# A change to a kernel

A Trainium2 kernel in raw Bass. Each change is traced through the code before it is run; then its result is given, and at the end why.

## The inputs

The reference program's inputs, by name, type and shape:

~~~text
x: float32 [32, 64, 128]
ctx_1024: float32 [32, 1601, 128]
mask_BxS2_bk0: bool [32, 1601]
L0_xattn_ln_x_g: float32 [128]
L0_xattn_ln_x_b: float32 [128]
L0_xattn_ln_l_g: float32 [128]
L0_xattn_ln_l_b: float32 [128]
L0_xattn_Wq: float32 [128, 1024]
L0_xattn_Wkv: float32 [128, 2048]
L0_xattn_Wout: float32 [1024, 128]
L0_xattn_ln_o_g: float32 [128]
L0_xattn_ln_o_b: float32 [128]
L0_attn_Wq: float32 [128, 128]
L0_attn_bq: float32 [128]
L0_attn_Wk: float32 [128, 128]
L0_attn_bk: float32 [128]
L0_attn_Wv: float32 [128, 128]
L0_attn_bv: float32 [128]
L0_attn_Wo: float32 [128, 128]
L0_attn_bo: float32 [128]
L0_attn_slopes: float32 [16]
L0_ffn_clip_x: float32 [1]
L0_ffn_clip_down: float32 [1]
L0_ffn_w_gate: float32 [352, 128]
L0_ffn_w_up: float32 [352, 128]
L0_ffn_w_down: float32 [128, 352]
~~~

## The kernel

This version passes the check below. Parts that the changes do not touch are left out, as marked.

~~~python
from contextlib import ExitStack
import numpy as np
import concourse.bass as bass
from concourse import mybir
F32 = mybir.dt.float32
F16 = mybir.dt.float16
BF16 = mybir.dt.bfloat16
U8 = mybir.dt.uint8
I32 = mybir.dt.int32
ALU = mybir.AluOpType
ACT = mybir.ActivationFunctionType
AX = mybir.AxisListType
B, M, N, D, H, E = 32, 64, 1601, 128, 16, 64
HQ = H * M
PAIRS = B // 2
P = 128
HALF = HQ // 2
LAG = 2
RING = 4
SRING = 2
EPS = 1e-5
AH, AE = 16, 8
FF = 352
FC = [(0, 128), (128, 128), (256, 96)]
TOK = B * M
# ... lines 26 to 29 left out
class Plan:
    def __init__(self, first, at):
        self.FIRST, self.KEYS = first, N - first
        self.FULL = self.KEYS // P
# ... lines 34 to 40 stand in the diff
        self.JOB_MAX = self.JOB_THI + self.GROUPS
        self.JOB_TLO = self.JOB_MAX + 8 * self.PARTS
        self.JOB_MT = self.JOB_TLO + self.GROUPS
# ... lines 44 to 51 stand in the diff
        return [j for j, step in enumerate(self.at["Q"]) if step == t]
    def max_jobs(self, t):
        j0 = self.JOB_MAX + sum(u for w, u in self.at["MAX"].items() if w < t)
        return range(j0, j0 + self.at["MAX"].get(t, 0))
WHOLE = Plan(0, dict(
    STATS={0: (0, 5), 1: (5, 9), 2: (9, 13)}, AGGR=3, RSTD=4, XHAT=6, MASK=7,
    XLO={8: (0, 3), 9: (3, 6), 10: (6, 9), 11: (9, 11), 12: (11, 13)}, ONES=13,
# ... lines 59 to 73 stand in the diff
    with es:
        sb = lambda name, shape, dt: es.enter_context(nc.sbuf_tensor(name, shape, dt))
        def happened(value):
            return not isinstance(value, int) or value > 0
        s_a_hi = es.enter_context(nc.semaphore("a_hi"))
        s_amax_ready = es.enter_context(nc.semaphore("amax_ready"))
        s_consts = es.enter_context(nc.semaphore("consts"))
# ... lines 81 to 107 left out
        s_ident = es.enter_context(nc.semaphore("ident"))
# ... lines 109 to 111 left out
        s_in_lat = es.enter_context(nc.semaphore("in_lat"))
# ... lines 113 to 121 left out
        s_jobs_made = es.enter_context(nc.semaphore("jobs_made"))
        s_jobs_taken = es.enter_context(nc.semaphore("jobs_taken"))
        s_kexp_ready = es.enter_context(nc.semaphore("kexp_ready"))
        s_lat_loaded = es.enter_context(nc.semaphore("lat_loaded"))
        s_lat_moments = es.enter_context(nc.semaphore("lat_moments"))
        s_lat_rstd = es.enter_context(nc.semaphore("lat_rstd"))
        s_lat_stored = es.enter_context(nc.semaphore("lat_stored"))
        s_lat_ve = es.enter_context(nc.semaphore("lat_ve"))
        s_lhat_ready = es.enter_context(nc.semaphore("lhat_ready"))
        s_lnT_ready = es.enter_context(nc.semaphore("lnT_ready"))
        s_lt_ready = es.enter_context(nc.semaphore("lt_ready"))
        s_mask32_ready = es.enter_context(nc.semaphore("mask32_ready"))
# ... lines 134 to 155 left out
        s_scores_ready = es.enter_context(nc.semaphore("scores_ready"))
# ... lines 157 to 161 left out
        s_setup_dve = es.enter_context(nc.semaphore("setup_dve"))
        s_setup_made = es.enter_context(nc.semaphore("setup_made"))
# ... lines 164 to 167 left out
        s_smax_ready = es.enter_context(nc.semaphore("smax_ready"))
# ... lines 169 to 171 left out
        s_tsc_shifted = es.enter_context(nc.semaphore("tsc_shifted"))
        s_uc_copied = es.enter_context(nc.semaphore("uc_copied"))
        s_ul_copied = es.enter_context(nc.semaphore("ul_copied"))
        s_un_ready = es.enter_context(nc.semaphore("un_ready"))
        s_up_made = es.enter_context(nc.semaphore("up_made"))
        s_values_done = es.enter_context(nc.semaphore("values_done"))
# ... lines 178 to 192 left out
        s_ctx_loaded = [es.enter_context(nc.semaphore(f"ctx_loaded{k}")) for k in range(2)]
        lnT_dram = nc.dram_tensor("lnT_dram", [2, D, TOK], F16).ap()
        ltT_dram = nc.dram_tensor("ltT_dram", [2, D, TOK], F16).ap()
        lt_dram = nc.dram_tensor("lt_dram", [TOK, 2, D], F16).ap()
        den_dram = nc.dram_tensor("den_dram", [2, HQ], F32).ap()
        raw = sb("raw", [P, 2, WHOLE.CH, D], F32)
        xt_h = sb("xt_h", [P, 2, WHOLE.CH, D], F16)
        xt_l = sb("xt_l", [P, 2, WHOLE.CH, D], F16)
        xtT_h = sb("xtT_h", [P, 2, WHOLE.CH * P], F16)
        xtT_l = sb("xtT_l", [P, 2, WHOLE.CH * P], F16)
        qkc_h = sb("qkc_h", [P, 2, HQ], F16)
        qkc_l = sb("qkc_l", [P, 2, HQ], F16)
        qkl_h = sb("qkl_h", [P, HQ], F16)
        qkl_l = sb("qkl_l", [P, HQ], F16)
        mrow = sb("mrow", [1, HQ], F16)
# ... lines 208 to 210 left out
        maskbias = sb("maskbias", [P, 2, WHOLE.CH], F32)
        p32 = sb("p32", [P, RING, HALF], F32)
        p_h = sb("p_h", [P, RING, HALF], F16)
# ... lines 214 to 220 stand in the diff
        rstd = sb("rstd", [P, WHOLE.CH], F32)
        a_h = sb("a_h", [P, 2, H, D], F16)
        a_l = sb("a_l", [P, 2, H, D], F16)
        b_w = sb("b_w", [P, 2, H, D], F32)
# ... lines 225 to 241 left out
        fold_map = words(8192, 4, D)
        wout_sb = words(10240, 8, D)
        lat = words(11264, PAIRS, D)
# ... lines 245 to 251 stand in the diff
        fwd = words(11520, FF)
        diag = words(11872, D)
        lnT_all = x2_all[:, :, :].rearrange("p a b -> p (a b)").bitcast(F16).rearrange("p (a b) -> p a b", a=2)
# ... lines 255 to 258 left out
        un = words(6144, 2, H, 2 * M)
        kexp = words(10240, 2, AH, M)
        tsc = words(12288, AH, M)
# ... lines 262 to 273 left out
        onesrow = sb("onesrow", [1, WHOLE.CH * P], F16)
        nhalf = sb("nhalf", [P, PAIRS], F32)
        epsrow = sb("epsrow", [P, PAIRS], F32)
        zrow = sb("zrow", [P, 1], F32)
        magic = sb("magic", [P, 1], F32)
        rows = {k: sb(f"row_{k}", [P, D], F32) for k in ("go", "bo", "abo", "abv")}
# ... lines 280 to 288 left out
        early = sb("early", [P, 2], F32)
# ... lines 290 to 315 left out
        sst = sb("sst", [P, PAIRS, 6], F32)
        smv = sb("smv", [P, PAIRS, 2], F32)
        sve = sb("sve", [P, PAIRS], F32)
        srs = sb("srs", [P, PAIRS], F32)
        smax = sb("smax", [P, AH], F32)
        sden = sb("sden", [P, 8, 2], F32)
        cx = sb("cx", [P, D], F32)
# ... lines 323 to 330 stand in the diff
        def setup_done(kind, k):
            q = SETUP.index((kind, k))
            who = LAST[kind]
            return {"act": s_setup_act, "dve": s_setup_dve}[who], sum(LAST[j] == who for j, _ in SETUP[:q + 1])
        def setup_bank(kind, k):
            return bank[SETUP.index((kind, k)) % 8]
        def setup_made(kind, k):
            return SETUP.index((kind, k)) + 1
        def head_of(hg, c):
            return 2 * (4 * (hg // 2) + c) + hg % 2
        def heads_of(t, k):
            cl, hg = divmod(k, 4)
            return t[:, cl, 8 * (hg // 2) + hg % 2:8 * (hg // 2) + 8:2, :]
        by_head = lambda bk: bk[:, :].rearrange("p (h d) -> p h d", h=4)
# ... lines 345 to 353 left out
        def slot_of(plan, k, t):
            return (k * plan.STEPS + t) % RING
# ... lines 356 to 359 left out
        def drain_pairs(plan, tail):
# ... lines 361 to 367 left out
        @block.sync
        def _(sp):
# ... lines 370 to 382 stand in the diff
                sp.wait_ge(s_jobs_taken, n * plan.JOBS + plan.JOBS)
                sp.dma_start(mrow[0:1, :], mT[:, :]).then_inc(s_shift_loaded, 16)
                sp.dma_start(qkc_h[127:128, par, :], mT[:, :]).then_inc(s_shift_loaded, 16)
            def den_rows(b, par):
                sp.wait_ge(s_ul_copied, 2 * b + 2)
                sp.wait_ge(s_uc_copied, 2 * b + 2)
# ... lines 389 to 482 left out
        def _(pool):
# ... lines 484 to 503 left out
            g.memset(onesrow[:, :], 1.0)
            g.memset(xt_l[:, :, :, 127:128], 0.0)
            g.memset(vblk[:, :, :, :], 0.0).then_inc(s_pool_c, 1)
# ... lines 507 to 513 stand in the diff
                g.tensor_tensor(sve[:, :], smv[:, :, 1], epsrow[:, :], ALU.add).then_inc(s_lat_ve, 1)
                pool.wait_ge(s_lat_ve, r + 1)
                g.tensor_tensor(srs[:, :], sve[:, :], nhalf[:, :], ALU.pow).then_inc(s_lat_rstd, 1)
            masked, count = setup_done("mask", WHOLE)
            pool.wait_ge(masked, count)
            def prep(plan, n, par, t):
                at, CH = plan.at, plan.CH
                if t == at["RSTD"]:
                    pool.wait_ge(s_ctx_moments, n + 1)
                    g.tensor_tensor(ve[:, 0:CH], mv[:, 0:CH, 1], epsrow[:, 0:CH], ALU.add).then_inc(s_ctx_ve, 1)
                    pool.wait_ge(s_ctx_ve, n + 1)
                    g.tensor_tensor(rstd[:, 0:CH], ve[:, 0:CH], nhalf[:, 0:CH], ALU.pow).then_inc(s_ctx_rstd, 1)
                if t == at["MASK"]:
                    pool.wait_ge(s_xt_hi_ready, n + 1)
                    g.tensor_copy(xt_h[:, par, 0:CH, 127:128], maskT16[plan][:, bass.ds(n, 1), :].rearrange("p o c -> p c o")).then_inc(s_mask_col, 1)
                    g.tensor_copy(maskbias[:, par, 0:CH], maskT32[plan][:, bass.ds(n, 1), :].rearrange("p o c -> p (o c)")).then_inc(s_maskbias_ready, 1)
# ... lines 530 to 534 left out
                if t == at["ONES"]:
                    pool.wait_ge(s_jobs_made, n * plan.JOBS + plan.JOB_THI + plan.GROUPS)
                    g.tensor_tensor(xt_h[:, par, 0:CH, 127], ones[:, 0:CH], ones[:, 0:CH], ALU.mult).then_inc(s_ones_col, 1)
# ... lines 538 to 544 stand in the diff
                at = plan.at
                if s in (at["P0"], at["P1"]):
                    r = (at["P0"], at["P1"]).index(s)
                    pool.wait_ge(s_moments_a, p * 2 + r + 1)
                    g.tensor_tensor(sve[:, r:r + 1], smv[:, r:r + 1, 1], epsrow[:, 0:1], ALU.add).then_inc(s_ve_a, 1)
                    pool.wait_ge(s_ve_a, p * 2 + r + 1)
                    g.tensor_tensor(srs[:, r:r + 1], sve[:, r:r + 1], nhalf[:, 0:1], ALU.pow).then_inc(s_rstd_a, 1)
                if s in at["KEXP"]:
                    k = at["KEXP"].index(s)
                    pool.wait_ge(s_qk_ready, p + 1)
                    if happened(2 * p):
# ... lines 556 to 564 stand in the diff
                    pool.wait_ge(s_ve_b, p + 1)
                    g.tensor_tensor(srs[:, 2:3], sve[:, 2:3], nhalf[:, 0:1], ALU.pow).then_inc(s_rstd_b, 1)
# ... lines 567 to 588 left out
        def _(act):
# ... lines 590 to 597 left out
            for kind, k in SETUP:
                bk = setup_bank(kind, k)
                if kind in ("wq", "wk", "wv"):
                    act.wait_ge(s_setup_made, setup_made(kind, k))
                    dst = wqT if kind == "wq" else (wkF if kind == "wk" else wvF)[k // 2]
# ... lines 603 to 616 left out
            def late_weights(s):
# ... lines 618 to 620 left out
                if s == LATE["awT"]:
                    act.wait_ge(s_late_made, 1)
                    a.activation(awT[:, :, :].rearrange("p k d -> p (k d)"), abank[0][:, :], ACT.Copy).then_inc(s_late_act, 1)
            def prep(plan, n, par, t):
                for j in plan.query_jobs(t):
                    act.wait_ge(s_jobs_made, n * plan.JOBS + plan.JOB_Q + j + 1)
                    col = slice(HALF * (j % 2), HALF * (j % 2) + HALF)
                    if j < 2:
# ... lines 629 to 649 stand in the diff
                a.activation(p_h[0:r, slot, :], p32[0:r, slot, :], ACT.Copy).then_inc(s_probs_hi_ready, 1)
            def copy_context_part(plan, b, h):
                act.wait_ge(s_values_done, b * plan.STEPS + plan.STEPS - 1 + h)
                if happened(b):
# ... lines 654 to 660 stand in the diff
            def tail(plan, p, s):
                at = plan.at
                if s == at["XHT_OUT"]:
                    act.wait_ge(s_attn_a, p * 3 + 2)
                    a.activation(xhT[:, :], abank[0][:, 0:P], ACT.Copy).then_inc(s_xhT_ready, 1)
                if s == at["QKV_OUT"]:
# ... lines 667 to 670 left out
                    a.activation(kT[:, :], abank[0][:, P:2 * P], ACT.Identity, bias=cols["bk"][:, :]).then_inc(s_qk_ready, 1)
# ... lines 672 to 679 left out
                if s == at["CXT_OUT"]:
                    act.wait_ge(s_attn_b, p * 7 + 6)
                    a.activation(cxT[:, :], abank[1][:, 0:P], ACT.Copy).then_inc(s_cxT_ready, 1)
            def attention(plan):
                for t in range(plan.STEPS):
                    prep(plan, 0, 0, t)
                def body(i, since, last):
                    for s in range(2 * plan.STEPS):
                        k, t = divmod(s, plan.STEPS)
                        b = i * 2 + k
                        probs(plan, i, k, t)
# ... lines 691 to 698 stand in the diff
                        if not since:
                            late_weights(s)
# ... lines 701 to 733 left out
        def _(pe):
            mm = nc.tensor.matmul
# ... lines 736 to 738 left out
            for q, (kind, k) in enumerate(SETUP):
# ... lines 740 to 754 left out
                if kind == "early":
                    pe.wait_ge(s_early_max, 1)
                    op = nc.tensor.transpose(bk[0:1, 0:B], early[0:B, 0:1], ident[0:B, 0:B])
                if kind == "mask":
# ... lines 759 to 766 stand in the diff
                    for c in range(4):
                        op = nc.tensor.transpose(bk[:, c * P:c * P + P], lat[:, 4 * k + c, :], ident[:, :])
                if kind == "ltT":
# ... lines 770 to 772 left out
                if kind in ("A", "B"):
                    cl, hg = divmod(k, 4)
# ... lines 775 to 811 left out
            def job(plan, n, par, j):
                bk, JOBS = jbank[j % 2], plan.JOBS
# ... lines 814 to 816 left out
                if j < plan.JOB_THI:
                    if j == 0:
                        pe.wait_ge(s_lnT_loaded, 16 * n + 16)
                    cl, hf = divmod(j, 2)
                    for h in range(8):
                        col, hh = slice(h * M, h * M + M), 8 * hf + h
# ... lines 823 to 825 left out
                elif j < plan.JOB_MAX or plan.JOB_TLO <= j < plan.JOB_MT:
# ... lines 827 to 832 left out
                    src = xt_h if hi else xt_l
                    c0 = 8 * ((j - plan.JOB_THI) if hi else (j - plan.JOB_TLO))
                    for c in range(c0, min(c0 + 8, plan.CH)):
                        op = nc.tensor.transpose(bk[:, :].bitcast(F16)[:, (c - c0) * P:(c - c0) * P + P], src[:, par, c, :], ident16[:, :])
                elif j < plan.JOB_TLO:
                    hq_tile, part = divmod(j - plan.JOB_MAX, plan.PARTS)
# ... lines 839 to 845 stand in the diff
                    else:
                        rest = plan.KEYS - 512 * part
# ... lines 848 to 852 left out
                op.then_inc(s_jobs_made, 1)
            def prep(plan, n, par, t):
# ... lines 855 to 862 left out
                if t == at["TLO"]:
                    for m in range(plan.GROUPS):
                        job(plan, n, par, plan.JOB_TLO + m)
                if t == at["MT"]:
# ... lines 867 to 909 stand in the diff
                if s in at["PROJ"]:
                    q = at["PROJ"].index(s)
                    if q == 0:
# ... lines 913 to 922 stand in the diff
                    nc.tensor.transpose(abank[0][:, 0:P], xh[:, :], ident[:, :]).then_inc(s_attn_a, 1)
                if s == at["QKV"]:
# ... lines 925 to 931 left out
                if s in at["SC"]:
                    hf = at["SC"].index(s)
# ... lines 934 to 1029 left out
        def _(dve):
            v = nc.vector
            def link(op):
                link.count += 1
# ... lines 1034 to 1044 stand in the diff
            for m, (gain, k) in enumerate((("gx", 0), ("gl", 1), ("gx", 0), ("gl", 1))):
                op = v.tensor_scalar(fold_map[:, m, :], ident[:, :], cols[gain][:, :], fold_col[:, k:k + 1], ALU.mult, ALU.subtract)
            link(op)
# ... lines 1048 to 1081 stand in the diff
                        dve.wait_ge(s_lnT_ready, 2 * k - 2)
                    v.tensor_scalar(lnT32[:, k % 2, :], bk[:, :], cols["gl"][:, :], cols["bl"][:, :], ALU.mult, ALU.add).then_inc(s_setup_dve, 1)
                    dve.wait_ge(s_lnT_ready, 2 * k + 1)
                    op = v.tensor_tensor(lnT_all[:, 1, 512 * k:512 * k + 512], lnT32[:, k % 2, :], lnT_all[:, 0, 512 * k:512 * k + 512], ALU.subtract)
                    op.then_inc(s_lnT_ready, 1)
# ... lines 1087 to 1095 stand in the diff
                link(v.tensor_scalar(tmp, tmp, MAGIC, QMAX, ALU.subtract, ALU.min))
                return v.tensor_scalar(dst, tmp, -QMAX - 1.0, None, ALU.max)
            def late_weights(s):
# ... lines 1099 to 1126 left out
                if s in LATE["fwT"]:
                    k = LATE["fwT"].index(s)
                    dve.wait_ge(s_late_made, 2 + k)
                    v.tensor_copy(fwT[:, k, :], abank[1 - k][:, :].bitcast(BF16)[:, 0:FF]).then_inc(s_late_dve, 1)
                if s == LATE["fwdT"]:
                    dve.wait_ge(s_late_made, 4)
                    v.tensor_copy(fwdT[:, 0:2, :].rearrange("p c d -> p (c d)"), abank[1][:, :].bitcast(BF16)[:, 0:2 * P])
                    v.tensor_copy(fwdT[0:96, 2, :], abank[1][0:96, :].bitcast(BF16)[:, 2 * P:3 * P]).then_inc(s_late_dve, 1)
                if s == LATE["wdrow"]:
                    dve.wait_ge(s_late_made, 5)
                    v.tensor_copy(wdrow[:, :], abank[0][:, 0:D]).then_inc(s_late_dve, 1)
            def prep(plan, n, par, t):
# ... lines 1139 to 1145 stand in the diff
                        v.bn_stats(st[:, c, :], raw[:, par, c, :])
                if t == at["AGGR"]:
                    dve.drain()
# ... lines 1149 to 1151 left out
                if t == at["XHAT"]:
# ... lines 1153 to 1157 left out
                    if happened((n - 1) * plan.STEPS):
                        dve.wait_ge(s_values_done, (n - 1) * plan.STEPS)
                    v.tensor_copy(xt_h[:, par, 0:CH, 0:127], raw[:, par, 0:CH, 0:127]).then_inc(s_xt_hi_ready, 1)
                for j in plan.query_jobs(t):
                    dve.wait_ge(s_jobs_made, n * JOBS + plan.JOB_Q + j + 1)
                    dve.wait_ge(s_qk_hi, 4 * n + j + 1)
                    col = slice(HALF * (j % 2), HALF * (j % 2) + HALF)
                    if j < 2:
                        op = v.scalar_tensor_tensor(qkc_l[:, par, col], jbank[j % 2][:, :], ident[:, 127:128], qkc_h[:, par, col], ALU.add, ALU.subtract)
                    else:
                        op = v.tensor_tensor(qkl_l[:, col], jbank[j % 2][:, :], qkl_h[:, col], ALU.subtract)
                    op.then_inc(s_jobs_taken, 1)
                if t in (at["THI_OUT"], at["TLO"]):
                    dst, j0 = (xtT_h, plan.JOB_THI) if t == at["THI_OUT"] else (xtT_l, plan.JOB_TLO)
                    for m in range(plan.GROUPS):
                        dve.wait_ge(s_jobs_made, n * JOBS + j0 + m + 1)
                        n_of = min(8, CH - 8 * m) * P
                        v.tensor_copy(dst[:, par, 8 * m * P:8 * m * P + n_of], jbank[(j0 + m) % 2][:, :].bitcast(F16)[:, 0:n_of]).then_inc(s_jobs_taken, 1)
                for j in plan.max_jobs(t):
                    dve.wait_ge(s_jobs_made, n * JOBS + j + 1)
                    hq_tile, part = divmod(j - plan.JOB_MAX, plan.PARTS)
                    width = 512 if part < plan.PARTS - 1 else plan.KEYS - 512 * part + M
                    v.tensor_reduce(mx[:, hq_tile, part:part + 1], jbank[j % 2][:, 0:width], AX.X, ALU.max).then_inc(s_jobs_taken, 1)
                if t == max(at["MAX"]):
                    dve.wait_ge(s_jobs_taken, n * JOBS + plan.JOB_TLO)
                    v.tensor_reduce(negm[:, :], mx[:, :, 0:plan.PARTS], AX.X, ALU.max, negate=True).then_inc(s_negm_ready, 1)
                if t == at["MT"]:
                    dve.wait_ge(s_jobs_made, n * JOBS + plan.JOB_MT + 1)
# ... lines 1186 to 1196 stand in the diff
                if t == plan.at["RDEN"]:
                    dve.wait_ge(s_den_col, 32 * b + 32)
                    if happened(b):
# ... lines 1200 to 1217 left out
            def tail(plan, p, s):
# ... lines 1219 to 1238 left out
                if s == at["VBLK"]:
                    v.tensor_tensor(x1b[:, :], x1[:, :], rows["abo"][:, :], ALU.add)
                    dve.wait_ge(s_qk_ready, p + 1)
                    for half in range(2):
                        rws = slice(64 * half, 64 * half + 64)
                        for k in range(2):
                            src = abank[0][rws, (2 + k) * P:(3 + k) * P].rearrange("p (a b e) -> p a b e", b=2, e=AE)[:, :, half, :]
# ... lines 1246 to 1248 left out
                if s in at["ALIBI"]:
                    hf = at["ALIBI"].index(s)
                    dve.wait_ge(s_attn_b, p * 7 + 1 + hf)
                    v.scalar_tensor_tensor(tsc[:, 8 * hf:8 * hf + 8, :], abank[1][:, :].rearrange("p (h k) -> p h k", k=M), AE ** -0.5,
                                           alibi[:, 8 * hf:8 * hf + 8, :], ALU.mult, ALU.add).then_inc(s_self_scores, 1)
# ... lines 1254 to 1259 stand in the diff
                    v.reciprocal(sden[:, :, :].unsqueeze(3), src[:, :, :, AE:AE + 1]).then_inc(s_sden_ready, 1)
                    dve.wait_ge(s_sden_ready, p + 1)
                    v.tensor_tensor(cx[:, :].rearrange("p (a b e) -> p a b e", b=2, e=AE), src[:, :, :, 0:AE],
                                    sden[:, :, :].unsqueeze(3).to_broadcast([P, 8, 2, AE]), ALU.mult).then_inc(s_cx_ready, 1)
                if s == at["X2"]:
                    dve.wait_ge(s_attn_b, p * 7 + 7)
                    v.tensor_tensor(x2[:, :], abank[1][:, 0:D], x1b[:, :], ALU.add).then_inc(s_x2_ready, 1)
# ... lines 1267 to 1365 left out
~~~

## The check

Each version is built for the chip and then run in the instruction-level simulator with its race detector on. The run must end, and the outputs must be finite and agree with the reference within bounds. A version can fail by a data race, a semaphore race, a deadlock, NaN or inf, wrong values, a read of memory that it has not written, or a refusal by the build. The simulator fills memory that was never written with NaN and refuses most reads of bytes that still belong to an earlier tile. The race detector takes semaphore waits and drains, with what follows from them, as order. Queue order serves between TensorE's matmuls and transposes, except in the row-tile case below; on another engine it does not order a compute instruction's write after an earlier compute instruction's read, whatever the distance. It also counts as data races, when nothing orders them, two engines on one PSUM bank and 32-partition quadrant, reads included; two matmuls from different row tiles of one tiling mode into one bank and quadrant; and two Pool instructions in which different Q7 cores both read or both write the same 16 partitions, the cores being counted from each operand's start partition. A wait on an engine's compute instruction covers its earlier compute instructions. Most reads of SBUF or PSUM bytes last written under another tensor's name are refused, padding included.

## Change 1, to the kernel above

~~~diff
--- before.py
+++ after.py
@@ -34,7 +34,13 @@
         self.TAIL = self.KEYS - self.FULL * P
         self.CH = self.FULL + 1
         self.TILES = self.CH + 1
-        self.STEPS = 2 * self.TILES
+        self.PAIRED = self.TAIL <= 64
+        self.CTX_DMAS = 3 if self.PAIRED else 2
+        self.LAT = 1 if self.PAIRED else 2
+        self.steps = []
+        for tile in range(self.TILES):
+            self.steps += [(tile, None)] if self.PAIRED and tile < 2 else [(tile, 0), (tile, 1)]
+        self.STEPS = len(self.steps)
         self.GROUPS = -(-self.CH // 8)
         self.PARTS = self.KEYS // 512 + 1
         self.JOB_Q, self.JOB_THI = 0, 4
@@ -44,8 +50,9 @@
         self.JOBS = self.JOB_MT + 1
         self.at = at
         self.POOL_LO = [t for t in range(self.STEPS) if t not in at["DVE_LO"]]
-    def rows(self, tile):
-        return M if tile == 0 else self.TAIL if tile == 1 else P
+    def rows(self, t):
+        tile, half = self.steps[t]
+        return P if half is None or tile > 1 else (M, self.TAIL)[tile]
     def chunk(self, tile):
         return self.CH - 1 if tile == 1 else tile - 2
     def query_jobs(self, t):
@@ -59,15 +66,15 @@
     Q=[2, 3, 4, 5], THI=8, THI_OUT=9, MAX={**{t: 3 for t in range(11, 21)}, 21: 2}, TLO=22, MT=24,
     DVE_LO=[4, 5, 6, 7], RDEN=8, UN=12,
     PROJ=[14, 15, 16, 17], M0=19, P0=19, X1=21, M1=22, P1=23, XH=24, XHT=25, XHT_OUT=26, QKV=27, QKV_OUT=28,
-    VBLK=29, KEXP=[30, 31], SC=[34, 36], ALIBI=[35, 37], SHIFT=38, EXP=40, PT=[41, 43], PT_OUT=[42, 44],
+    VBLK=29, KEXP=[30, 31], SC=[34, 36], ALIBI=[35, 37], EXP=40, PT=[41, 43], PT_OUT=[42, 44],
     PV=45, CX=47, CXT=48, CXT_OUT=49, WO=50, X2=51, P2=51, XF=53))
 WINDOW = Plan(N - 448, dict(
     STATS={0: (0, 4)}, AGGR=0, RSTD=0, XHAT=1, MASK=1, XLO={2: (0, 4)}, ONES=3,
-    Q=[0, 0, 1, 1], THI=2, THI_OUT=2, MAX={3: 3, 4: 3, 5: 2}, TLO=6, MT=6,
-    DVE_LO=[1, 9], RDEN=5, UN=9,
-    PROJ=[10, 11, 12, 13], M0=14, P0=15, X1=16, M1=16, P1=17, XH=18, XHT=19, XHT_OUT=19, QKV=20, QKV_OUT=20,
-    VBLK=21, KEXP=[21, 22], SC=[24, 26], ALIBI=[25, 27], SHIFT=29, EXP=30, PT=[31, 32], PT_OUT=[31, 32],
-    PV=33, CX=34, CXT=35, CXT_OUT=35, WO=36, X2=37, P2=38, XF=39))
+    Q=[0, 0, 1, 1], THI=2, THI_OUT=2, MAX={3: 3, 4: 3, 5: 2}, TLO=5, MT=5,
+    DVE_LO=[1, 7], RDEN=3, UN=6,
+    PROJ=[7, 8], M0=9, P0=10, X1=11, M1=11, P1=12, XH=13, XHT=14, XHT_OUT=14, QKV=15, QKV_OUT=15,
+    VBLK=16, KEXP=[16, 17], SC=[18, 20], ALIBI=[19, 21], EXP=22, PT=[23, 24], PT_OUT=[23, 24],
+    PV=25, CX=26, CXT=27, CXT_OUT=27, WO=28, X2=29, P2=30, XF=31))
 def program(nc, x, ctx, mask, lnx_g, lnx_b, lnl_g, lnl_b, wq, wkv, wout, lno_g, lno_b,
             a_wq, a_bq, a_wk, a_bk, a_wv, a_bv, a_wo, a_bo, slopes, clip_x, clip_d, w_gate, w_up, w_down, out):
     es = ExitStack()
@@ -214,7 +221,7 @@
         p_l = sb("p_l", [P, RING, HALF], F16)
         lnT = sb("lnT", [P, 2, M], F16)
         ltT = sb("ltT", [P, 2, 2, M], F16)
-        lt = sb("lt", [M, 2, 2, D], F16)
+        lt = sb("lt", [P, 2, 2, D], F16)
         st = sb("st", [P, WHOLE.CH, 6], F32)
         mv = sb("mv", [P, WHOLE.CH, 2], F32)
         ve = sb("ve", [P, WHOLE.CH], F32)
@@ -245,7 +252,7 @@
         lt_hi = words(13312, 1024).bitcast(F16).rearrange("p (a b) -> p a b", a=PAIRS)
         lt_lo = xtT_l[:, :, :].rearrange("p a b -> p (a b)")[:, 0:2048].rearrange("p (a b) -> p a b", a=PAIRS)
         lnT32 = xtT_h[:, :, :].rearrange("p a b -> p (a b)").bitcast(F32)[:, 0:1024].rearrange("p (a b) -> p a b", a=2)
-        mask32 = p32[0:B, :, :].rearrange("p a b -> p (a b)")[:, 0:N]
+        mask32 = p32[0:B, :, :].rearrange("p a b -> p (a b)")[:, 0:N + M]
         mask8 = qkl_l[:, :].bitcast(U8)[0:B, 0:N]
         fw = words(10240, 768).rearrange("p (g c n) -> p g c n", g=2, c=3)
         aw = words(11008, 4, D)
@@ -323,8 +330,8 @@
         cxT = sb("cxT", [P, D], F32)
         bank = [es.enter_context(nc.psum_tensor(f"bank{k}", [P, 512], F32)) for k in range(8)]
         ubank, sbank, jbank, abank = bank[0:2], bank[2:4], bank[4:6], bank[6:8]
-        SETUP = ([("wq", 0), ("wq", 1), ("early", 0)] + [("wk", k) for k in range(4)] + [("wv", k) for k in range(4)]
-                 + [("B", k) for k in range(8)] + [("A", k) for k in range(8)]
+        SETUP = ([("wq", 0), ("wq", 1), ("early", 0)] + [("wk", k) for k in range(4)] + [("A", k) for k in range(8)]
+                 + [("wv", k) for k in range(4)] + [("B", k) for k in range(8)]
                  + [("lnT", k) for k in range(4)] + [("mask", WINDOW), ("mask", WHOLE)] + [("ltT", k) for k in range(4)])
         LAST = {"wq": "act", "wk": "act", "wv": "act", "B": "act", "ltT": "act",
                 "early": "dve", "A": "dve", "mask": "dve", "lnT": "dve"}
@@ -370,13 +377,15 @@
             def load_ctx(plan, b, par):
                 mid = plan.FIRST + plan.FULL * P
                 sp.dma_start(raw[:, par, 0:plan.FULL, :], ctx[bass.ds(b, 1), plan.FIRST:mid, :].rearrange("o (p c) d -> (o p) c d", c=plan.FULL)).then_inc(s_ctx_loaded[par], 16)
-                sp.dma_start(raw[0:plan.TAIL, par, plan.FULL, :], ctx[bass.ds(b, 1), mid:N, :].rearrange("o p d -> (o p) d")).then_inc(s_ctx_loaded[par], 16)
+                for half in range(2 if plan.PAIRED else 1):
+                    sp.dma_start(raw[M * half:M * half + plan.TAIL, par, plan.FULL, :], ctx[bass.ds(b, 1), mid:N, :].rearrange("o p d -> (o p) d")).then_inc(s_ctx_loaded[par], 16)
             def load_queries(n):
                 sp.dma_start(lnT[:, :, :], lnT_dram[:, :, bass.ds(n * M, M)].rearrange("s d q -> d s q")).then_inc(s_lnT_loaded, 16)
             def load_latents(n, par):
                 cols_of = bass.ds(n * M, M)
                 sp.dma_start(ltT[:, par, :, :], ltT_dram[:, :, cols_of].rearrange("s d q -> d s q")).then_inc(s_lat_loaded, 16)
-                sp.dma_start(lt[:, par, :, :], lt_dram[cols_of, :, :]).then_inc(s_lat_loaded, 16)
+                for half in range(2):
+                    sp.dma_start(lt[M * half:M * half + M, par, :, :], lt_dram[cols_of, :, :]).then_inc(s_lat_loaded, 16)
             def load_rows(plan, n, par):
                 sp.wait_ge(s_jobs_made, n * plan.JOBS + plan.JOB_TLO)
                 sp.dma_start(xtT_h[127:128, par, 0:plan.CH * P], onesrow[:, 0:plan.CH * P]).then_inc(s_shift_loaded, 16)
@@ -507,7 +516,6 @@
             for plan in (WHOLE, WINDOW):
                 g.memset(maskT16[plan][:, :, :], 0.0)
                 g.memset(maskT32[plan][:, :, :], 0.0)
-            g.memset(early[:, :], 0.0)
             g.memset(hmax[:, :], 0.0).then_inc(s_consts, 1)
             for r in range(2):
                 pool.wait_ge(s_lat_moments, r + 1)
@@ -538,7 +546,7 @@
             def rest(plan, i, k, t):
                 if t in plan.at["DVE_LO"]:
                     return
-                gg, r, slot = (i * 2 + k) * plan.STEPS + t, plan.rows(t // 2), slot_of(plan, k, t)
+                gg, r, slot = (i * 2 + k) * plan.STEPS + t, plan.rows(t), slot_of(plan, k, t)
                 pool.wait_ge(s_probs_hi_ready, gg + 1)
                 g.tensor_tensor(p_l[0:r, slot, :], p32[0:r, slot, :], p_h[0:r, slot, :], ALU.subtract).then_inc(s_probs_lo_pool, 1)
             def tail(plan, p, s):
@@ -556,9 +564,6 @@
                         pool.wait_ge(s_self_scores, 2 * p)
                     g.tensor_tensor(kexp[:, k, :, :], kT[:, k * M:k * M + M].unsqueeze(1).to_broadcast([P, AH, M]),
                                     blockmask[:, :].unsqueeze(2).to_broadcast([P, AH, M]), ALU.mult).then_inc(s_kexp_ready, 1)
-                if s == at["SHIFT"]:
-                    pool.wait_ge(s_smax_ready, p + 1)
-                    g.tensor_tensor(tsc[:, :, :], tsc[:, :, :], smax[:, :].unsqueeze(2).to_broadcast([P, AH, M]), ALU.subtract).then_inc(s_tsc_shifted, 1)
                 if s == at["P2"]:
                     pool.wait_ge(s_moments_b, p + 1)
                     g.tensor_tensor(sve[:, 2:3], smv[:, 2:3, 1], epsrow[:, 0:1], ALU.add).then_inc(s_ve_b, 1)
@@ -629,21 +634,21 @@
                         a.activation(qkc_h[:, par, col], jbank[j % 2][:, :], ACT.Identity, bias=ident[:, 127:128]).then_inc(s_qk_hi, 1)
                     else:
                         if j == 2 and happened(n):
-                            act.wait_ge(s_scores_ready, (n - 1) * plan.STEPS + 2)
+                            act.wait_ge(s_scores_ready, (n - 1) * plan.STEPS + plan.LAT)
                         a.activation(qkl_h[:, col], jbank[j % 2][:, :], ACT.Copy).then_inc(s_qk_hi, 1)
             def probs(plan, i, k, t):
                 b = i * 2 + k
-                gg, tile, r, slot = b * plan.STEPS + t, t // 2, plan.rows(t // 2), slot_of(plan, k, t)
+                gg, tile, r, slot = b * plan.STEPS + t, plan.steps[t][0], plan.rows(t), slot_of(plan, k, t)
                 act.wait_ge(s_scores_ready, gg + 1)
                 formed, count = rest_done(plan, b, t, RING)
                 if happened(count):
                     act.wait_ge(formed, count)
-                if t == 2:
+                if t == plan.LAT:
                     act.wait_ge(s_maskbias_ready, b + 1)
                 bias = zrow[0:r, :] if tile == 0 else maskbias[0:r, k, plan.chunk(tile):plan.chunk(tile) + 1]
                 a.activation(p32[0:r, slot, :], sbank[t % SRING][0:r, :], ACT.Exp, bias=bias).then_inc(s_probs_ready, 1)
             def heads(plan, i, k, t):
-                gg, r, slot = (i * 2 + k) * plan.STEPS + t, plan.rows(t // 2), slot_of(plan, k, t)
+                gg, r, slot = (i * 2 + k) * plan.STEPS + t, plan.rows(t), slot_of(plan, k, t)
                 act.wait_ge(s_probs_ready, gg + 1)
                 if happened(gg - RING + 1):
                     act.wait_ge(s_values_done, gg - RING + 1)
@@ -654,7 +659,7 @@
                     act.wait_ge(s_un_ready, b)
                 a.activation(u_c[:, HALF * h:HALF * h + HALF], ubank[h][:, :], ACT.Copy).then_inc(s_uc_copied, 1)
             def copy_latents_part(plan, b, k, h):
-                act.wait_ge(s_values_done, b * plan.STEPS + h + 1)
+                act.wait_ge(s_values_done, b * plan.STEPS + min(h + 1, plan.LAT))
                 if happened(b - 1):
                     act.wait_ge(s_un_ready, b - 1)
                 a.activation(u_l[:, k, HALF * h:HALF * h + HALF], ubank[h][:, :], ACT.Copy).then_inc(s_ul_copied, 1)
@@ -691,8 +696,9 @@
                         heads(plan, i, k, t)
                         if t in (LAG - 2, LAG - 1) and (since or k == 1):
                             copy_context_part(plan, b - 1, t - LAG + 2)
-                        if t in (LAG, LAG + 1):
-                            copy_latents_part(plan, b, k, t - LAG)
+                        for h in range(2):
+                            if t == LAG + min(h, plan.LAT - 1):
+                                copy_latents_part(plan, b, k, h)
                         if not (last and k == 1):
                             prep(plan, b + 1, 1 - k, t)
                         background(plan, i, since, s, tail)
@@ -759,8 +765,8 @@
                     pe.wait_ge(s_mask32_ready, 1)
                     mid = k.FIRST + k.FULL * P
                     for c in range(k.CH):
-                        src = mask32[:, k.FIRST + c:mid:k.FULL] if c < k.FULL else mask32[:, mid:N]
-                        n = P if c < k.FULL else k.TAIL
+                        n = P if c < k.FULL or k.PAIRED else k.TAIL
+                        src = mask32[:, k.FIRST + c:mid:k.FULL] if c < k.FULL else mask32[:, mid:mid + n]
                         op = nc.tensor.transpose(bk[0:n, c * B:c * B + B], src, ident[0:B, 0:B])
                 if kind == "lnT":
                     pe.wait_ge(s_lhat_ready, 2)
@@ -839,7 +845,7 @@
                     if j == plan.JOB_MAX:
                         pe.wait_ge(s_qk_hi, 4 * n + 4)
                         pe.wait_ge(s_jobs_taken, n * JOBS + plan.JOB_MAX)
-                        pe.wait_ge(s_lat_loaded, 32 * n + 32)
+                        pe.wait_ge(s_lat_loaded, 48 * n + 48)
                     col = slice(hq_tile * P, hq_tile * P + P)
                     if part < plan.PARTS - 1:
                         op = mm(bk[:, :], qkc_h[:, par, col], xtT_h[:, par, 512 * part:512 * part + 512], start=True, stop=True)
@@ -867,43 +873,52 @@
                     job(plan, n, par, plan.JOB_MT)
             def scores(plan, i, k, t):
                 b = i * 2 + k
-                gg, tile, hf = b * plan.STEPS + t, t // 2, t % 2
-                r, bk = plan.rows(tile), sbank[t % SRING]
+                gg, (tile, half) = b * plan.STEPS + t, plan.steps[t]
+                bk = sbank[t % SRING]
                 if t == 0:
                     pe.wait_ge(s_jobs_taken, b * plan.JOBS + plan.JOBS)
                     pe.wait_ge(s_shift_loaded, 48 * b + 48)
                 if happened(gg - SRING + 1):
                     pe.wait_ge(s_probs_ready, gg - SRING + 1)
-                col = slice(HALF * hf, HALF * hf + HALF)
+                r = M if half is None else plan.rows(t)
+                parts = [(bk[r * hf:r * hf + r, :] if half is None else bk[0:r, :], slice(HALF * hf, HALF * hf + HALF))
+                         for hf in ((0, 1) if half is None else (half,))]
                 if tile == 0:
-                    mm(bk[0:r, :], ltT[:, k, 0, :], qkl_h[:, col], start=True, stop=False)
-                    mm(bk[0:r, :], ltT[:, k, 0, :], qkl_l[:, col], start=False, stop=False)
-                    mm(bk[0:r, :], ltT[:, k, 1, :], qkl_h[:, col], start=False, stop=False)
-                    op = mm(bk[0:r, :], onesrow[0:1, 0:r], mrow[0:1, col], start=False, stop=True)
+                    keys_h, keys_l, q_h, q_l = ltT[:, k, 0, :], ltT[:, k, 1, :], qkl_h, qkl_l
                 else:
                     at = slice(plan.chunk(tile) * P, plan.chunk(tile) * P + r)
-                    mm(bk[0:r, :], xtT_h[:, k, at], qkc_h[:, k, col], start=True, stop=False)
-                    mm(bk[0:r, :], xtT_h[:, k, at], qkc_l[:, k, col], start=False, stop=False)
-                    op = mm(bk[0:r, :], xtT_l[:, k, at], qkc_h[:, k, col], start=False, stop=True)
+                    keys_h, keys_l, q_h, q_l = xtT_h[:, k, at], xtT_l[:, k, at], qkc_h[:, k, :], qkc_l[:, k, :]
+                for dst, col in parts:
+                    op = mm(dst, keys_h, q_h[:, col], start=True, stop=False)
+                for dst, col in parts:
+                    op = mm(dst, keys_h, q_l[:, col], start=False, stop=False)
+                for dst, col in parts:
+                    op = mm(dst, keys_l, q_h[:, col], start=False, stop=tile > 0)
+                if tile == 0:
+                    for dst, col in parts:
+                        op = mm(dst, onesrow[0:1, 0:r], mrow[0:1, col], start=False, stop=True)
                 op.then_inc(s_scores_ready, 1)
             def values(plan, b, k, t):
-                tile, hf = t // 2, t % 2
-                r, slot, bk = plan.rows(tile), slot_of(plan, k, t), ubank[t % 2]
+                tile, half = plan.steps[t]
+                slot = slot_of(plan, k, t)
                 formed, count = rest_done(plan, b, t, 0)
                 pe.wait_ge(formed, count)
-                if tile == 0:
-                    if happened(2 * b - 1 + hf):
-                        pe.wait_ge(s_uc_copied, 2 * b - 1 + hf)
-                    v_h, v_l = lt[:, k, 0, :], lt[:, k, 1, :]
-                else:
-                    c = plan.chunk(tile)
-                    v_h, v_l = xt_h[0:r, k, c, :], xt_l[0:r, k, c, :]
+                halves = (0, 1) if half is None else (half,)
+                if tile == 0 and happened(2 * b - 1 + max(halves)):
+                    pe.wait_ge(s_uc_copied, 2 * b - 1 + max(halves))
                 if tile == 1:
-                    pe.wait_ge(s_ul_copied, 2 * b + hf + 1)
+                    pe.wait_ge(s_ul_copied, 2 * b + max(halves) + 1)
                     pe.wait_ge(s_ones_col, b + 1)
-                mm(bk[:, :], v_h, p_h[0:r, slot, :], start=tile < 2, stop=False)
-                mm(bk[:, :], v_l, p_h[0:r, slot, :], start=False, stop=False)
-                op = mm(bk[:, :], v_h, p_l[0:r, slot, :], start=False, stop=tile in (0, plan.TILES - 1))
+                r = M if half is None else plan.rows(t)
+                parts = [(ubank[hf], slice(r * hf, r * hf + r) if half is None else slice(0, r)) for hf in halves]
+                c = plan.chunk(tile)
+                v_h, v_l = (lt[:, k, 0, :], lt[:, k, 1, :]) if tile == 0 else (xt_h[:, k, c, :], xt_l[:, k, c, :])
+                for bk, at in parts:
+                    mm(bk[:, :], v_h[at, :], p_h[at, slot, :], start=tile < 2, stop=False)
+                for bk, at in parts:
+                    mm(bk[:, :], v_l[at, :], p_h[at, slot, :], start=False, stop=False)
+                for bk, at in parts:
+                    op = mm(bk[:, :], v_h[at, :], p_l[at, slot, :], start=False, stop=tile in (0, plan.TILES - 1))
                 op.then_inc(s_values_done, 1)
             def tail(plan, p, s):
                 at = plan.at
@@ -913,10 +928,11 @@
                         pe.wait_ge(s_un_ready, 2 * p + 2)
                         if happened(p):
                             pe.wait_ge(s_vblk_ready, p)
-                    for m in range(8 * q, 8 * q + 8):
+                    share = 2 * H // len(at["PROJ"])
+                    for m in range(share * q, share * q + share):
                         cl, h = divmod(m, H)
-                        op = mm(abank[0][:, 0:D], un[:, cl, h, :], b_w[:, cl, h, :], start=m == 0, stop=m == 31)
-                    if q == 3:
+                        op = mm(abank[0][:, 0:D], un[:, cl, h, :], b_w[:, cl, h, :], start=m == 0, stop=m == 2 * H - 1)
+                    if s == at["PROJ"][-1]:
                         op.then_inc(s_attn_a, 1)
                 if s == at["XHT"]:
                     pe.wait_ge(s_xh_ready, p + 1)
@@ -1034,11 +1050,25 @@
                 op.then_inc(s_dve_link, 1)
                 dve.wait_ge(s_dve_link, link.count)
             link.count = 0
+            dve.wait_ge(s_in_lat, 16)
+            def lat_moments():
+                for c in range(PAIRS):
+                    op = v.bn_stats(sst[:, c, :], lat[:, c, :])
+                link(op)
+                for c in range(PAIRS):
+                    op = v.bn_aggr(smv[:, c, :], sst[:, c, :])
+                op.then_inc(s_lat_moments, 1)
+            def lat_centred():
+                for c in range(PAIRS):
+                    op = v.tensor_scalar(lat[:, c, :], lat[:, c, :], smv[:, c, 0:1], srs[:, c:c + 1], ALU.subtract, ALU.mult)
+                return op
+            lat_moments()
             dve.wait_ge(s_in_small, 5 * 16)
-            dve.wait_ge(s_consts, 1)
-            v.tensor_copy(mask32[:, :], mask8[:, :]).then_inc(s_mask32_ready, 1)
+            v.tensor_copy(mask32[:, N:N + M], mask8[:, N - M:N])
+            v.tensor_copy(mask32[:, 0:N], mask8[:, :]).then_inc(s_mask32_ready, 1)
             dve.wait_ge(s_mask32_ready, 1)
             v.tensor_reduce(early[0:B, 0:1], mask32[:, 0:WINDOW.FIRST], AX.X, ALU.max).then_inc(s_early_max, 1)
+            dve.wait_ge(s_ident, 1)
             v.tensor_tensor(fold_col[:, 0:1], cols["gx"][:, :], ident[:, 127:128], ALU.mult)
             v.tensor_tensor(fold_col[:, 1:2], cols["gl"][:, :], ident[:, 127:128], ALU.mult)
             link(v.tensor_tensor(fold_col[:, 2:3], cols["bl"][:, :], cols["bx"][:, :], ALU.subtract))
@@ -1048,34 +1078,27 @@
             for m, shift in ((1, fold_col[:, 2:3]), (2, cols["bx"][:, :]), (3, cols["bl"][:, :])):
                 op = v.tensor_copy(fold_map[:, m, 127:128], shift)
             op.then_inc(s_maps_ready, 1)
+            dve.wait_ge(s_lat_rstd, 1)
+            lat_centred().then_inc(s_lhat_ready, 1)
+            dve.wait_ge(s_lhat_ready, 1)
+            lat_moments()
             dve.wait_ge(s_setup_made, setup_made("early", 0))
             link(v.tensor_reduce(early[0:1, 1:2], setup_bank("early", 0)[0:1, 0:B], AX.X, ALU.max))
             link(v.tensor_copy(early_flag[0:1, :], early[0:1, 1:2]))
             v.memset(lt_hi[:, :, 127:128], 1.0).then_inc(s_early_ready, 1)
             v.memset(lt_lo[:, :, 127:128], 0.0).then_inc(s_setup_dve, 1)
-            for r in range(2):
-                if r == 0:
-                    dve.wait_ge(s_in_lat, 16)
-                for c in range(PAIRS):
-                    op = v.bn_stats(sst[:, c, :], lat[:, c, :])
-                link(op)
-                for c in range(PAIRS):
-                    op = v.bn_aggr(smv[:, c, :], sst[:, c, :])
-                op.then_inc(s_lat_moments, 1)
-                dve.wait_ge(s_lat_rstd, r + 1)
-                for c in range(PAIRS):
-                    op = v.tensor_scalar(lat[:, c, :], lat[:, c, :], smv[:, c, 0:1], srs[:, c:c + 1], ALU.subtract, ALU.mult)
-                op.then_inc(s_lhat_ready, 1)
-                dve.wait_ge(s_lhat_ready, r + 1)
+            for k in range(8):
+                dve.wait_ge(s_setup_made, setup_made("A", k))
+                dve.wait_ge(s_a_hi, k + 1)
+                v.tensor_tensor(heads_of(a_l, k), by_head(setup_bank("A", k)), heads_of(a_h, k), ALU.subtract).then_inc(s_setup_dve, 1)
+            dve.wait_ge(s_lat_rstd, 2)
+            lat_centred().then_inc(s_lhat_ready, 1)
+            dve.wait_ge(s_lhat_ready, 2)
             v.tensor_copy(lt_hi[:, :, 0:127], lat[:, :, 0:127]).then_inc(s_lt_ready, 1)
             dve.wait_ge(s_lt_ready, 1)
             v.tensor_tensor(lt_lo[:, :, 0:127], lat[:, :, 0:127], lt_hi[:, :, 0:127], ALU.subtract).then_inc(s_lt_ready, 1)
             for kind, k in SETUP:
                 bk = setup_bank(kind, k)
-                if kind == "A":
-                    dve.wait_ge(s_setup_made, setup_made(kind, k))
-                    dve.wait_ge(s_a_hi, k + 1)
-                    v.tensor_tensor(heads_of(a_l, k), by_head(bk), heads_of(a_h, k), ALU.subtract).then_inc(s_setup_dve, 1)
                 if kind == "lnT":
                     dve.wait_ge(s_setup_made, setup_made(kind, k))
                     if k >= 2:
@@ -1087,9 +1110,10 @@
                 if kind == "mask":
                     dve.wait_ge(s_setup_made, setup_made(kind, k))
                     view = lambda r, c0, c1: bk[0:r, c0 * B:c1 * B].rearrange("p (c b) -> p b c", b=B)
+                    tail = P if k.PAIRED else k.TAIL
                     for dst, neg in ((maskT16[k], NEG16), (maskT32[k], NEG32)):
                         v.tensor_scalar(dst[:, :, 0:k.FULL], view(P, 0, k.FULL), 1.0, -neg, ALU.subtract, ALU.mult)
-                        op = v.tensor_scalar(dst[0:k.TAIL, :, k.FULL:k.CH], view(k.TAIL, k.FULL, k.CH), 1.0, -neg, ALU.subtract, ALU.mult)
+                        op = v.tensor_scalar(dst[0:tail, :, k.FULL:k.CH], view(tail, k.FULL, k.CH), 1.0, -neg, ALU.subtract, ALU.mult)
                     op.then_inc(s_setup_dve, 1)
             def round8(dst, src, inv, rws, tmp):
                 link(v.tensor_scalar(tmp, src, inv, MAGIC, ALU.mult, ALU.add))
@@ -1139,7 +1163,7 @@
                 at, CH, JOBS = plan.at, plan.CH, plan.JOBS
                 if t in at["STATS"]:
                     if t == 0:
-                        dve.wait_ge(s_ctx_loaded[par], ctx_count(n, par))
+                        dve.wait_ge(s_ctx_loaded[par], ctx_count(plan, n, par))
                         if happened(n):
                             dve.wait_ge(s_ctx_rstd, n)
                     for c in range(*at["STATS"][t]):
@@ -1186,11 +1210,11 @@
                     if happened(48 * n):
                         dve.wait_ge(s_shift_loaded, 48 * n)
                     v.tensor_copy(mT[:, :], jbank[plan.JOB_MT % 2][0:8, 0:P]).then_inc(s_jobs_taken, 1)
-            def ctx_count(n, par):
-                return (n - par) * 16 + 32
+            def ctx_count(plan, n, par):
+                return (n - par) * 8 * plan.CTX_DMAS + 16 * plan.CTX_DMAS
             def rest(plan, i, k, t):
                 if t in plan.at["DVE_LO"]:
-                    gg, r, slot = (i * 2 + k) * plan.STEPS + t, plan.rows(t // 2), slot_of(plan, k, t)
+                    gg, r, slot = (i * 2 + k) * plan.STEPS + t, plan.rows(t), slot_of(plan, k, t)
                     dve.wait_ge(s_probs_hi_ready, gg + 1)
                     v.tensor_tensor(p_l[0:r, slot, :], p32[0:r, slot, :], p_h[0:r, slot, :], ALU.subtract).then_inc(s_probs_lo_dve, 1)
             def normalise(plan, b, par, t, pair):
@@ -1254,6 +1278,8 @@
                     if hf == 1:
                         dve.wait_ge(s_self_scores, 2 * p + 2)
                         v.tensor_reduce(smax[:, :], tsc[:, :, :], AX.X, ALU.max).then_inc(s_smax_ready, 1)
+                        dve.wait_ge(s_smax_ready, p + 1)
+                        v.tensor_tensor(tsc[:, :, :], tsc[:, :, :], smax[:, :].unsqueeze(2).to_broadcast([P, AH, M]), ALU.subtract).then_inc(s_tsc_shifted, 1)
                 if s == at["CX"]:
                     dve.wait_ge(s_attn_b, p * 7 + 5)
                     src = abank[1][:, 0:8 * 18].rearrange("p (a b e) -> p a b e", b=2, e=AE + 1)
~~~

### Trace

1. Hunks in order.
 - Plan: adds `PAIRED`, `CTX_DMAS`, `LAT`, `steps`; `STEPS = len(self.steps)`; `rows` takes a step.
 - Tables: WHOLE drops `SHIFT`. WINDOW moves most entries, among them `TLO=5, MT=5`, `RDEN=3`, `UN=6`, two `PROJ` steps, `XF=31`.
 - Buffers: `lt` gets 128 partitions; `mask32` gets N+M columns.
 - `SETUP`: A moves before wv and B.
 - SP: tail of `raw` loaded twice when paired; `lt` loaded into both halves.
 - Pool: memset of `early` and the SHIFT subtraction removed.
 - ACT: row counts and `LAT` waits.
 - PE: paired mask transposes, scores, values; `s_lat_loaded` by 48; PROJ share.
 - DVE: setup reordered, mask duplicate, `ctx_count`, shift of `tsc`.

2. Plan numbers. WHOLE: KEYS 1601, FULL 12, TAIL 65, CH 13, not paired, STEPS 28, as before. WINDOW: KEYS 448, FULL 3, TAIL 64, CH 4, TILES 5, paired, steps (0,None), (1,None), then (2,0) to (4,1): STEPS 8. GROUPS 1, PARTS 448//512+1 = 1. So JOB_Q 0, JOB_THI 4, JOB_MAX 5, JOB_TLO 13, JOB_MT 14, JOBS 15. The MAX table gives t=3: jobs 5, 6, 7; t=4: 8, 9, 10; t=5: 11, 12.

3. Can the table put TLO on the step where MAX ends? Before, MAX ended at 5 and TLO was 6; in WHOLE they are 21 and 22. Now both are 5. The DVE `prep` runs, in this order, first `if t in (at["THI_OUT"], at["TLO"])` and only then `for j in plan.max_jobs(t)`. At t=5, n=0 the first block executes `dve.wait_ge(s_jobs_made, n * JOBS + j0 + m + 1)` with j0=13, m=0, so it waits for 14 jobs made. Jobs 11 and 12 have not been reduced by DVE then; their `tensor_reduce ... then_inc(s_jobs_taken, 1)` stands later in the same DVE stream.

4. Can PE make the 14th job without those reductions? `bk, JOBS = jbank[j % 2], plan.JOBS`: two banks. Job 11 uses jbank[1], job 12 jbank[0], job 13 jbank[1] again. Job 13 transposes `xt_l` into the bank that holds job 11's scores, which DVE must still read. Taken at that point are jobs 0 to 10, so `s_jobs_taken` is 11. Any wait that protects jbank[1] needs job 11 taken, a count of 12. PE's job-reuse waits (lines 814 to 816) are left out, so their exact form is not printed. With such a wait PE waits for DVE at 12 while DVE waits for PE at 14: a cycle. Without one, job 13 would overwrite job 11 before its maximum is read, which would be a fault of another kind. Two alternating banks plus a `s_jobs_taken` semaphore incremented by DVE for every job indicate that the wait exists.

5. Could PE emit TLO before the last MAX jobs at t=5? `s_jobs_made` counts in PE order and `s_jobs_made >= n * JOBS + j + 1` style waits identify jobs by count, so job 13 must be the 14th. DVE's own `dve.wait_ge(s_jobs_taken, n * JOBS + plan.JOB_TLO)` likewise counts 13 taken before TLO. The order 11, 12, 13 stands. THI at t=2 is a different case: its query jobs are at 0 and 1, and the `query_jobs` loop precedes the THI block.

6. Does the collision occur on the first trip? `attention` runs `prep(plan, 0, 0, t)` for all t before the body, so WINDOW meets it at n=0, t=5, before any score. It needs only the WINDOW branch to be run; WHOLE is untouched by it.

7. Paired scores. Outputs are `bk[0:64]` and `bk[64:128]` of one sbank: different quadrants, so `start=True` of one clears no bits of the other, as the Trainium skill's PSUM page gives the zero region per bank and quadrant. The exponent then reads 128 rows, with `zrow[0:128]` or `maskbias[0:128]`. This closes.

8. Paired values. `lt[64:128]` and `p_h[64:128]` form a second row tile, writing ubank[1]; the first writes ubank[0]. No two row tiles of one mode share a bank. `s_values_done` sits on the last matmul; the Trainium skill's TensorE page states that matmuls complete in program order. `s_uc_copied` waits for 2b, `s_ul_copied` for 2b+2; ACT copies both latent halves at t=2, before PE's step 1 values. Closed.

9. Are rows 64 to 127 of the paired tail written? `raw[64:128]` by the second DMA, so `CTX_DMAS` 3: first use waits 48, n=2 waits 96, matching. `mask32[:, 1537:1665]` is covered by N+M = 1665 columns, the last 64 copied from `mask8[:, 1537:1601]`; p32 gives 2048 columns. `lt` has three DMAs with ltT, hence `48 * n + 48`.

10. Setup. `s_setup_dve` increments in order early, A×8, lnT×4, mask×2, as `SETUP` counts them. The removed `s_consts` wait ordered Pool's memsets of `maskT16`; DVE now waits `s_lat_rstd`, incremented by Pool after those memsets, before the mask writes. `early` is read only in `[0:B, 0:1]` and `[0:1, 1:2]`, each written by DVE first. Lines that feed A (775 to 811) are left out, so whether A's waits survive its move is not decided here.

11. Shift on DVE. `dve.wait_ge(s_smax_ready, p + 1)` orders the reduction before the in-place write of `tsc`. The next write of `smax` follows the `s_attn_b` wait of a later pair, and before that DVE waits `s_attn_b` p*7+5 at CX. ACT's EXP lines are left out.

12. Tail timing. Two bodies of 16 steps hold XF=31; PROJ 7 follows UN 6. RDEN=3 stands before MT=5, as it stood before MT earlier. No fault shown.

13. Weighing. The only fault that printed lines force is step 3's: DVE waits for job 13 in front of its own release of job 11's bank, met in WINDOW's first prep on every schedule. With the bank guard in PE it is a hang; a missing guard would make job 13 overwrite job 11 before its maximum is read instead, which is less likely. The forecast is a deadlock between DVE and PE over jbank at t=5.

Verdict before the run: it deadlocks (chance of passing: 4 in 100).

### Result

The version failed with a data race.

~~~text
RaceCondition: Single-core race (core 0)
READ(epsrow) without proper synchronization with prior op WRITE(epsrow) which is Pool instruction #17, but this READ is only synchronized with Pool instructions through #13.
Prior Instruction I-749 :  PL Memset out=[dt.float32@epsrow_set:[[16, 128], [1, 16]]] mode=Const constant=925353388 
Current Instruction I-760 :  PL TensorTensor wait:S[lat_moments]>=1 out=[dt.float32@sve_set:[[16, 128], [1, 16]]] in=[dt.float32@smv_set+1:[[32, 128], [2, 16]], dt.float32@epsrow_set:[[16, 128], [1, 16]]] op=AluOpType.add  update:S[lat_ve]++1
~~~

## Trying a fix

The reader is Pool's `sve` add, let go by `lat_moments>=1`; the writer is Pool's own memset of `epsrow`, instruction #17, while the reader is ordered only after Pool's #13. Formerly DVE waited `s_consts` before its moments, so `s_lat_moments` carried Pool's memsets back to Pool. The change puts `lat_moments()` first and removes `dve.wait_ge(s_consts, 1)`. Pool must wait for its own `s_consts` before the loop; this also covers `nhalf` and, through `s_lat_rstd`, DVE's mask writes, without delaying DVE's early moments. Steps 3 to 5 remain: `TLO=5` meets `MAX` at 5, and DVE waits for 14 jobs made before taking job 11, whose bank job 13 likely awaits. Eight MAX jobs must end at step 4.

~~~diff
--- before.py
+++ after.py
@@ -71,5 +71,5 @@
 WINDOW = Plan(N - 448, dict(
     STATS={0: (0, 4)}, AGGR=0, RSTD=0, XHAT=1, MASK=1, XLO={2: (0, 4)}, ONES=3,
-    Q=[0, 0, 1, 1], THI=2, THI_OUT=2, MAX={3: 3, 4: 3, 5: 2}, TLO=5, MT=5,
+    Q=[0, 0, 1, 1], THI=2, THI_OUT=2, MAX={3: 4, 4: 4}, TLO=5, MT=5,
     DVE_LO=[1, 7], RDEN=3, UN=6,
     PROJ=[7, 8], M0=9, P0=10, X1=11, M1=11, P1=12, XH=13, XHT=14, XHT_OUT=14, QKV=15, QKV_OUT=15,
@@ -518,4 +518,5 @@
                 g.memset(maskT32[plan][:, :, :], 0.0)
             g.memset(hmax[:, :], 0.0).then_inc(s_consts, 1)
+            pool.wait_ge(s_consts, 1)
             for r in range(2):
                 pool.wait_ge(s_lat_moments, r + 1)
~~~

The memset of `hmax` follows the other constants on Pool, so waiting for its increment orders `epsrow` and `nhalf` before their readers; it depends on nothing from DVE. The table now gives jobs 5 to 8 at step 3 and 9 to 12 at step 4, all taken and `negm` formed before TLO at 5. Four jobs in a step lean on the same two-bank alternation as three. Left-out setup waits, or another reader that relied on the removed `s_consts` wait, remain the risk. Chance of passing: 73 in 100.

The patched version passed the check.

The pass confirms that the two hunks together suffice; neither was tested alone, and the patched version was not run on a chip. The wait cures the race. DVE's mask writes were ordered through `s_lat_rstd` without the patch as well. `nhalf` and PE's bank guard rest on left-out lines. "must end at step 4" is too strong: putting DVE's `max_jobs` loop before its TLO block should also serve.

## Why change 1 failed

By the check, semaphore waits and drains give order, and Pool's queue position does not cover this read after a write. Before the change, the order ran from the memsets through DVE's wait to Pool's read. Chip harm is unclear: both operands start at partition 0, so each Q7 core reads what it wrote itself. The Trainium skill's GPSIMD Engine Reference warns of stale reads where a different core wrote the partitions.

The trace in hindsight. Step 10 went wrong. It says the removed `s_consts` wait "ordered Pool's memsets of `maskT16`" and checks DVE's later writes, which do hold. It assumed the wait served DVE alone. Following `pool.wait_ge(s_lat_moments, r + 1)` back to the moved `lat_moments()` shows only `s_in_lat` ahead of it on the printed DVE lines.

Step 13 is therefore false in calling the `jbank` hang the only fault that printed lines force; the setup read comes earlier than any `prep`.

Steps 3 to 5 reason soundly about order: job 13 shares `jbank[1]` with job 11, and DVE waited for job 13 first. No run showed that fault, since the race stopped the failing version. It is likely real, as a hang or, without the bank guard, as job 13 overwriting job 11; the patched version does not have it, because its MAX jobs end a step before TLO.

To carry over. When a change deletes or moves past a cross-engine wait, list every engine whose later waits inherited order through it, including the engine that did the original writes and reads them back itself.
